# A change to a kernel

A Trainium2 kernel in raw Bass. Each change is traced through the code before it is run; then its result is given, and at the end why.

## The inputs

From the reference program:

~~~python
kernel_name = 'mk_recurrent_d1_jaxref_r8_d548a4'
~~~

The reference program's inputs, by name, type and shape:

~~~text
L0_attn_X: float32 [4, 1024, 128]
L0_attn_Wq: float32 [128, 1024]
L0_attn_Wk: float32 [128, 1024]
L0_attn_Wv: float32 [128, 1024]
L0_attn_Wpost: float32 [1024, 128]
L0_ffn_weight: float32 [128, 128]
L0_ffn_bias: float32 [128]
~~~

## The kernel

This version passes the check below. Parts that the changes do not touch are left out, as marked.

~~~python
from contextlib import ExitStack
import concourse.bass as bass
from concourse import mybir
def gated_attention_kernel(nc, x, wq, wk, wv, wpost, ffn_w, ffn_b, ident_in, eye8_in, out):
    F32, F32R = mybir.dt.float32, mybir.dt.float32r
    ALU, ACT, AX = mybir.AluOpType, mybir.ActivationFunctionType, mybir.AxisListType
    P = 128
    B, S, D = x.shape
    HD = wq.shape[1]
    DH = 64
    HP = HD // (2 * DH)
    NP = B * HP
    NT = B * S // P
    KT = S // P
    HALF = 512
    LN_EPS, Q_EPS, Q_MAX, QB = 1e-5, 1e-30, 7.5, 32
    xn_d = nc.dram_tensor("xn_scratch", (NT, P, D), F32, kind="Internal").ap()
    gate_d = nc.dram_tensor("gate_scratch", (NT, P, D), F32, kind="Internal").ap()
    xT_d = nc.dram_tensor("xT_scratch", (B, P, S), F32, kind="Internal").ap()
    att_d = nc.dram_tensor("att_scratch", (NP, P, S), F32, kind="Internal").ap()
    x_t = x.rearrange("b (t p) d -> p (b t) d", p=P)
# ... lines 22 to 181 stand in the diff
            return n, base + LAST2.index(use)
# ... lines 183 to 189 stand in the diff
        m, c = place(n, use)
        return m * U + (c + 1)
    def reads(n, use):
        m, c = place(n, use)
# ... lines 194 to 202 left out
    with ExitStack() as ctx:
        sb = lambda n, s, d=F32: ctx.enter_context(nc.sbuf_tensor(n, s, d))
        sem = lambda n: ctx.enter_context(nc.semaphore(n))
        w_qk = [sb(f"w_qk{z}", [P, 2, P]) for z in (0, 1)]
        w_v = [sb(f"w_v{z}", [P, P]) for z in (0, 1)]
        xT = [sb(f"xTs{z}", [P, S]) for z in (0, 1)]
        q_hi = [[sb(f"q_hi{z}{h}", [P, S], F32R) for h in (0, 1)] for z in (0, 1)]
# ... lines 210 to 212 left out
        q_hm = [[sb(f"q_hm{z}{h}", [P, S], F32R) for h in (0, 1)] for z in (0, 1)]
        k_hh = [[sb(f"k_hh{z}{h}", [P, S], F32R) for h in (0, 1)] for z in (0, 1)]
        k_l1 = [[sb(f"k_l1{z}{h}", [P, S], F32R) for h in (0, 1)] for z in (0, 1)]
        vals = [sb(f"vals{z}", [P, KT, P]) for z in (0, 1)]
        NPB = 4
        probs = [[sb(f"probs{h}{k}", [P, S]) for k in range(NPB)] for h in (0, 1)]
        psum_t = [sb(f"prob_sum{h}", [P, S]) for h in (0, 1)]
        raw = [sb(f"raw{z}", [P, S]) for z in (0, 1)]
        att = [sb(f"att{z}", [P, S]) for z in (0, 1)]
        inv = sb("inv_sum", [P, S])
        q_raw, k_raw = sb("q_raw", [P, S]), sb("k_raw", [P, S])
        half_maxes = [sb(f"half_maxes{h}", [P, KT, 2]) for h in (0, 1)]
        maxes = [sb(f"maxes{h}", [P, KT]) for h in (0, 1)]
# ... lines 226 to 234 stand in the diff
        xT_loaded = [sem(f"xT_loaded{z}") for z in (0, 1)]
        stacked = [sem(f"stacked{z}") for z in (0, 1)]
        stored = [sem(f"stored{z}") for z in (0, 1)]
        work_filled, work_read = sem("work_filled"), [sem(f"work_read{k}") for k in (0, 1)]
        maxima_ready = [sem(f"maxima_ready{h}") for h in (0, 1)]
        highs_ready, lows_ready = sem("highs_ready"), sem("lows_ready")
        scores_ready = [sem(f"scores_ready{h}") for h in (0, 1)]
        probs_ready = [sem(f"probs_ready{h}") for h in (0, 1)]
        probs_summed = [sem(f"probs_summed{h}") for h in (0, 1)]
        pv_done, acc_read = sem("pv_done"), sem("acc_read")
        inverted, normalised = sem("inverted"), sem("normalised")
        STACKS = 12
        own = [(0, DH), (DH, P)]
        other = [(DH, P), (0, DH)]
        halves = (slice(0, HALF), slice(HALF, S))
        block = ctx.enter_context(nc.Block())
        def above(eng, s, value):
            if type(value) is not int or value > 0:
# ... lines 253 to 258 stand in the diff
        def _(sp):
            def load_w_qk(m, z):
# ... lines 261 to 270 stand in the diff
                    for dst, src in ((q_hl[z][h][a:b, :], q_hi[z][h][a:b, :]), (q_hl[z][h][c:d, :], q_lo[a:b, :]),
# ... lines 272 to 282 stand in the diff
                load_w_qk(m + 2, m)
                sp.wait_ge(highs_ready, 3 * m + 3)
                sp.wait_ge(lows_ready, 3 * m + 3)
                stack(m)
# ... lines 287 to 300 stand in the diff
                    for h in (0, 1):
                        sp.wait_ge(scores_ready[h], n * KT + KT)
                    stack(z)
# ... lines 304 to 314 stand in the diff
                sp.wait_ge(xT_loaded[z], 16 * (NP // 2 + 1 - z))
        @block.tensor
        def _(pe):
            mm = nc.tensor.matmul
            def fill(n, use):
                m, c = place(n, use)
                above(pe, work_read[c % 2], m * (U // 2) + c // 2)
                return work[c % 2]
            def project(n, name, m_round, zm, which):
                pe.wait_ge(wqk_loaded[zm], m_round * 32 + 32)
                pe.wait_ge(xT_loaded[zm], m_round * 16 + 16)
                for half in (0, 1):
                    w = fill(n, (name, half))
                    mm(w[:, :], w_qk[zm][:, which, :], xT[zm][:, halves[half]], start=True, stop=True).then_inc(work_filled, 1)
# ... lines 329 to 342 left out
            def turn(n, h, count):
                w = fill(n, ("turn", h))
                pe.wait_ge(maxima_ready[h], count)
                mm(w[0:KT, 0:P], maxes[h][:, :], ident[:, :], start=True, stop=True).then_inc(work_filled, 1)
            def score_part(z, h, j, part):
                left, right = ((k_hh, q_hl), (k_l1, q_hm))[part]
                for hf in halves:
                    last = mm(scores[h][:, hf], left[z][h][:, j * P:(j + 1) * P], right[z][h][:, hf],
                              start=(part == 0), stop=(part == 1))
                return last
            def score(n, z, h, j):
                above(pe, probs_ready[h], n * KT + j)
                score_part(z, h, j, 0)
                score_part(z, h, j, 1).then_inc(scores_ready[h], 1)
            def first_scores(n, z, ahead1):
# ... lines 358 to 368 stand in the diff
            def weigh(n, z, j, half):
                if half == 0:
                    for h in (0, 1):
                        pe.wait_ge(probs_ready[h], n * KT + j + 1)
# ... lines 373 to 379 left out
                if half == 1:
                    last.then_inc(pv_done, 1)
            def sums(n):
                for h in (0, 1):
                    pe.wait_ge(probs_summed[h], n * (KT - 1))
                for half in (0, 1):
                    w = fill(n, ("den", half))
                    for h in (0, 1):
# ... lines 388 to 406 stand in the diff
                ahead2 = not is_int or n < NP - 2
                pe.wait_ge(stacked[z], i * (16 * STACKS) + 16 * STACKS)
                first_scores(n, z, ahead1)
                for j in range(1, KT):
# ... lines 411 to 413 left out
                    weigh(n, z, j - 1, 0)
                    if j == 1 and (not is_int or n > 0):
                        sums(n)
                    if ahead2 and j == 2:
# ... lines 418 to 423 stand in the diff
                    if ahead1 and not soon:
                        max_scores(n, 1, j, 1 - z)
                    score(n, z, 1, j)
# ... lines 427 to 440 stand in the diff
            def out_of_work(n, name, dst):
                for half in (0, 1):
                    use = (name, half)
                    is_filled(act, n, use)
                    sa.copy(dst[:, halves[half]], work[bank(n, use)][:, :]).then_inc(work_read[bank(n, use)], 1)
            def split_q(n, name, rounds, zm, lows):
# ... lines 447 to 451 left out
                for h in (0, 1):
                    a, b = own[h]
                    sa.copy(q_hi[zm][h][a:b, :], q_raw[a:b, :]).then_inc(highs_ready, 1)
            def split_k(n, name, zm, lows):
                above(act, lows_ready, lows)
                out_of_work(n, name, k_raw)
                for half in (0, 1):
                    is_read(act, n, (name, half))
                sa.copy(k_hi[zm][:, :], k_raw[:, :]).then_inc(highs_ready, 1)
            def copy_v(n, name, zm):
                out_of_work(n, name, vals[zm][:, :, :].rearrange("p t e -> p (t e)"))
# ... lines 463 to 473 stand in the diff
                if j >= NPB:
                    above(act, probs_summed[h], n * (KT - 1) + max(1, j - NPB))
                else:
                    above(act, probs_summed[h], n * (KT - 1) + (j + KT - NPB - (KT - 1)))
                sa.activation(probs[h][j % NPB][:, :], scores[h][:, :], ACT.Exp, scale=DH ** -0.5).then_inc(probs_ready[h], 1)
            def copy_acc(n, z, i):
                act.wait_ge(pv_done, n * KT + KT)
                above(act, normalised, n - 1)
                sa.copy(raw[z][:, :], acc[:, :]).then_inc(acc_read, 1)
            def section(n, z, i):
                is_int = type(n) is int
                ahead1 = not is_int or n < NP - 1
                ahead2 = not is_int or n < NP - 2
                for j in range(KT):
# ... lines 488 to 493 stand in the diff
                        split_k(n, "k", z, n * 3 + 6)
                    if ahead1 and j == 6:
                        copy_v(n, "v", 1 - z)
                    exps(n, z, 1, j)
                copy_acc(n, z, i)
            pairs(act, section)
# ... lines 500 to 506 stand in the diff
                        pool.wait_ge(probs_ready[h], n * KT + j + 1)
                        if j == 1 and (type(n) is not int or n > 0):
                            is_filled(pool, n, ("den", 1))
                        if j > 1:
# ... lines 511 to 517 stand in the diff
            def low(n_highs, dst, raw_in, his, z_other, rounds_other):
                dve.wait_ge(highs_ready, n_highs)
                above(dve, stacked[z_other], rounds_other * (16 * STACKS))
                for hi, (a, b) in his:
                    v.tensor_tensor(dst[a:b, :], raw_in[a:b, :], hi[a:b, :], ALU.subtract).then_inc(lows_ready, 1)
            def maxima(n, h, k):
                for half in (0, 1):
                    use = ("max", h, k, half)
                    is_filled(dve, n, use)
                    v.tensor_reduce(half_maxes[h][:, k, half:half + 1], work[bank(n, use)][:, :], AX.X,
                                    ALU.max).then_inc(work_read[bank(n, use)], 1)
            def join_maxima(n, h):
                for half in (0, 1):
                    is_read(dve, n, ("max", h, KT - 1, half))
                v.tensor_reduce(maxes[h][:, :], half_maxes[h][:, :, :], AX.X, ALU.max).then_inc(maxima_ready[h], 1)
            def max_rows(n, h, zm):
                use = ("turn", h)
                is_filled(dve, n, use)
                w, r = work[bank(n, use)], other[h][0]
                v.tensor_tensor(q_hm[zm][h][r:r + KT, :].rearrange("r (k p) -> r k p", k=KT),
                                w[0:KT, 0:P].unsqueeze(1).broadcast_to([KT, KT, P]),
                                neg_eye[:, :].unsqueeze(2).broadcast_to([KT, KT, P]), ALU.mult).then_inc(work_read[bank(n, use)], 1)
            def invert(n, k):
                if k == 0:
                    for half in (0, 1):
# ... lines 543 to 567 stand in the diff
            low_k(6, 1, 0, 1)
            for k in range(KT):
                for h in (0, 1):
                    maxima(None, h, k)
# ... lines 572 to 574 left out
                max_rows(None, h, 0)
            def section(n, z, i):
                is_int = type(n) is int
# ... lines 578 to 583 stand in the diff
                part = 0
# ... lines 585 to 592 stand in the diff
                        low_q(n * 3 + 8, z, 1 - z, i + 1 + z, heads=(j - 3,))
                    if ahead2 and j == 6:
                        low_k(n * 3 + 9, z, 1 - z, i + 1 + z)
                if ahead1:
                    for h in (0, 1):
# ... lines 598 to 622 stand in the diff
        written = [sem(f"written{z}") for z in (0, 1)]
        block = ctx.enter_context(nc.Block())
        def chunks(eng, body):
            for c in (0, 1):
                body(c, c, 0)
            with eng.Fori(1, NC // 2) as i:
                for z in (0, 1):
# ... lines 630 to 661 stand in the diff
                    for h in range(HP):
                        last = nc.tensor.matmul(pp[z][:, t * D:(t + 1) * D], gel[z][:, h, t * P:(t + 1) * P], wp[:, h, :],
                                                start=(h == 0), stop=(h == HP - 1))
                last.then_inc(post_done, 1)
            chunks(pe, body)
# ... lines 667 to 681 stand in the diff
        @block.gpsimd
        def _(pool):
            def body(c, z, i):
                pool.wait_ge(result_done, c + 1)
                pool.dma_start(out_t[:, bass.ds(c * TC, TC), :], os[z][:, :, :]).then_inc(written[z], 16)
            chunks(pool, body)
            for z in (0, 1):
                pool.wait_ge(written[z], 16 * NC // 2)
# ... lines 690 to 707 left out
~~~

## The check

Each version is built for the chip and then run in the instruction-level simulator with its race detector on. The run must end, and the outputs must be finite and agree with the reference within bounds. A version can fail by a data race, a semaphore race, a deadlock, NaN or inf, wrong values, a read of memory that it has not written, or a refusal by the build. The simulator fills memory that was never written with NaN and refuses most reads of bytes that still belong to an earlier tile. The race detector takes semaphore waits and drains, with what follows from them, as order. Queue order serves between TensorE's matmuls and transposes, except in the row-tile case below; on another engine it does not order a compute instruction's write after an earlier compute instruction's read, whatever the distance. It also counts as data races, when nothing orders them, two engines on one PSUM bank and 32-partition quadrant, reads included; two matmuls from different row tiles of one tiling mode into one bank and quadrant; and two Pool instructions in which different Q7 cores both read or both write the same 16 partitions, the cores being counted from each operand's start partition. A wait on an engine's compute instruction covers its earlier compute instructions. Most reads of SBUF or PSUM bytes last written under another tensor's name are refused, padding included.

## Change 1, to the kernel above

~~~diff
--- before.py
+++ after.py
@@ -22,160 +22,31 @@
     out_t = out.rearrange("b (t p) d -> p (b t) d", p=P)
     xn_t = xn_d.rearrange("t p d -> p t d")
     gate_t = gate_d.rearrange("t p d -> p t d")
-    with ExitStack() as ctx:
-        sb = lambda n, s, d=F32: ctx.enter_context(nc.sbuf_tensor(n, s, d))
-        sem = lambda n: ctx.enter_context(nc.semaphore(n))
-        X = sb("X", [P, NT, D])
-        Y = sb("Y", [P, NT + 1, D])
-        T1 = sb("T1", [P, NT + 1, D])
-        T2 = sb("T2", [P, NT + 1, D])
-        T3 = sb("T3", [P, NT + 1, D])
-        xT = sb("xT", [P, NT * D])
-        dT = sb("dT", [P, (NT + 1) * D])
-        ident = sb("ident", [P, P])
-        bias = sb("bias", [P, D])
-        st = sb("st", [P, 6, NT])
-        bmax = sb("bmax", [P, (NT + 1) * D // QB])
-        brec = sb("brec", [P, (NT + 1) * D // QB])
-        ps = ctx.enter_context(nc.psum_tensor("ps", [P, 8, HALF], F32))
-        x_loaded, w_loaded, c_loaded = sem("x_loaded"), sem("w_loaded"), sem("c_loaded")
-        dve_step = sem("dve_step")
-        var_ready, root_ready = sem("var_ready"), sem("root_ready")
-        xn_ready, quant_ready = sem("xn_ready"), sem("quant_ready")
-        bank_filled, bank_read = sem("bank_filled"), sem("bank_read")
-        gate_pre, gate_ready = sem("gate_pre"), sem("gate_ready")
-        saved = sem("saved")
-        NG = (NT + 3) // 4
-        block = ctx.enter_context(nc.Block())
-        @block.sync
-        def _(sp):
-            sp.dma_start(X[:, :, :], x_t).then_inc(x_loaded, 16)
-            sp.dma_start(Y[:, NT, :], ffn_w).then_inc(w_loaded, 16)
-            sp.dma_start(ident[:, :], ident_in).then_inc(c_loaded, 16)
-            sp.dma_start(bias[:, :], ffn_b.rearrange("(a d) -> a d", a=1).broadcast_to([P, D])).then_inc(c_loaded, 16)
-            sp.wait_ge(xn_ready, 1)
-            sp.dma_start(xn_t, Y[:, 0:NT, :]).then_inc(saved, 16)
-            sp.wait_ge(bank_read, NG)
-            sp.dma_start(xT_d.rearrange("b p s -> p b s"),
-                         xT[:, :].rearrange("p (b s) -> p b s", b=B)).then_inc(saved, 16)
-            sp.wait_ge(gate_ready, NG)
-            sp.dma_start(gate_t, T1[:, 0:NT, :]).then_inc(saved, 16)
-            sp.wait_ge(saved, 48)
-        @block.vector
-        def _(dve):
-            n_steps = [0]
-            def chained(ins):
-                n_steps[0] += 1
-                ins.then_inc(dve_step, 1)
-                dve.wait_ge(dve_step, n_steps[0])
-            v = nc.vector
-            Xc, Sq = T1[:, 0:NT, :], T2[:, 0:NT, :]
-            mean, var, root, r, t = (st[:, k, :] for k in range(5))
-            wide = lambda a: a.unsqueeze(2).broadcast_to([P, NT, D])
-            dve.wait_ge(x_loaded, 16)
-            chained(v.tensor_reduce(mean, X[:, :, :], AX.X, ALU.add))
-            chained(v.tensor_scalar(mean, mean, 1.0 / D, None, ALU.mult))
-            chained(v.tensor_tensor(Xc, X[:, :, :], wide(mean), ALU.subtract))
-            chained(v.tensor_tensor(Sq, Xc, Xc, ALU.mult))
-            chained(v.tensor_reduce(var, Sq, AX.X, ALU.add))
-            v.tensor_scalar(var, var, 1.0 / D, LN_EPS, ALU.mult, ALU.add).then_inc(var_ready, 1)
-            dve.wait_ge(root_ready, 1)
-            chained(v.reciprocal(r, root))
-            chained(v.tensor_tensor(t, r, r, ALU.mult))
-            chained(v.tensor_tensor(t, t, var, ALU.mult))
-            chained(v.tensor_scalar(t, t, -0.5, 1.5, ALU.mult, ALU.add))
-            chained(v.tensor_tensor(r, r, t, ALU.mult))
-            v.tensor_tensor(Y[:, 0:NT, :], Xc, wide(r), ALU.mult).then_inc(xn_ready, 1)
-            dve.wait_ge(xn_ready, 1)
-            for g in range(NG):
-                dve.wait_ge(bank_filled, g + 1)
-                v.tensor_copy(xT[:, g * HALF:(g + 1) * HALF], ps[:, g % 8, :]).then_inc(bank_read, 1)
-            NBk = (NT + 1) * D // QB
-            bl = lambda a: a.rearrange("p t (c q) -> p (t c) q", q=QB)
-            sc = bmax[:, :].unsqueeze(2).broadcast_to([P, NBk, QB])
-            q, s_, c = bl(T1[:, :, :]), bl(T2[:, :, :]), bl(T3[:, :, :])
-            dve.wait_ge(w_loaded, 16)
-            chained(v.tensor_reduce(bmax[:, :], bl(Y[:, :, :]), AX.X, ALU.max, apply_absolute_value=True))
-            chained(v.tensor_scalar(bmax[:, :], bmax[:, :], 1.0 / Q_MAX, Q_EPS, ALU.mult, ALU.max))
-            chained(v.reciprocal(brec[:, :], bmax[:, :]))
-            chained(v.tensor_tensor(q, bl(Y[:, :, :]), brec[:, :].unsqueeze(2).broadcast_to([P, NBk, QB]), ALU.mult))
-            chained(v.tensor_tensor(c, q, q, ALU.mult))
-            chained(v.tensor_scalar(s_, c, 4.0, None, ALU.is_ge))
-            chained(v.tensor_scalar(c, c, 16.0, 2.0, ALU.is_ge, ALU.mult))
-            chained(v.tensor_tensor(s_, c, s_, ALU.add))
-            chained(v.tensor_scalar(s_, s_, 1.0, 0.0625, ALU.add, ALU.mult))
-            BIG = 1.5 * 2.0 ** 24
-            chained(v.scalar_tensor_tensor(c, s_, BIG, q, ALU.mult, ALU.add))
-            chained(v.scalar_tensor_tensor(c, s_, -BIG, c, ALU.mult, ALU.add))
-            chained(v.tensor_tensor(q, q, c, ALU.subtract))
-            chained(v.tensor_tensor(q, q, s_, ALU.add))
-            chained(v.scalar_tensor_tensor(q, q, 0.0, s_, ALU.is_le, ALU.mult))
-            chained(v.scalar_tensor_tensor(c, q, -2.0, c, ALU.mult, ALU.add))
-            v.tensor_tensor(c, c, sc, ALU.mult).then_inc(quant_ready, 1)
-            for g in range(NG + 1):
-                dve.wait_ge(bank_filled, NG + g + 1)
-                n = D if g == 0 else HALF
-                at = NT * D if g == 0 else (g - 1) * HALF
-                v.tensor_copy(dT[:, at:at + n], ps[:, (NG + g) % 8, 0:n]).then_inc(bank_read, 1)
-            for g in range(NG):
-                dve.wait_ge(c_loaded, 32)
-                dve.wait_ge(bank_filled, 2 * NG + 1 + g + 1)
-                v.tensor_tensor(T2[:, 4 * g:4 * g + 4, :],
-                                ps[:, (2 * NG + 1 + g) % 8, :].rearrange("p (t d) -> p t d", d=D),
-                                bias[:, :].unsqueeze(1).broadcast_to([P, 4, D]), ALU.add).then_inc(gate_pre, 1)
-        @block.scalar
-        def _(act):
-            act.wait_ge(var_ready, 1)
-            nc.scalar.activation(st[:, 2, :], st[:, 1, :], ACT.Sqrt).then_inc(root_ready, 1)
-            for g in range(NG):
-                act.wait_ge(gate_pre, g + 1)
-                nc.scalar.activation(T1[:, 4 * g:4 * g + 4, :], T2[:, 4 * g:4 * g + 4, :], ACT.Silu).then_inc(gate_ready, 1)
-        @block.tensor
-        def _(pe):
-            pe.wait_ge(c_loaded, 32)
-            pe.wait_ge(xn_ready, 1)
-            for g in range(NG):
-                if g >= 8:
-                    pe.wait_ge(bank_read, g - 7)
-                for k in range(4):
-                    last = nc.tensor.transpose(ps[:, g % 8, k * D:(k + 1) * D], Y[:, 4 * g + k, :], ident[:, :])
-                last.then_inc(bank_filled, 1)
-            pe.wait_ge(quant_ready, 1)
-            for g in range(NG + 1):
-                pe.wait_ge(bank_read, NG + g - 7)
-                for k in range(1 if g == 0 else 4):
-                    tile = NT if g == 0 else 4 * (g - 1) + k
-                    last = nc.tensor.transpose(ps[:, (NG + g) % 8, k * D:(k + 1) * D], T3[:, tile, :], ident[:, :])
-                last.then_inc(bank_filled, 1)
-            for g in range(NG):
-                pe.wait_ge(bank_read, max(2 * NG + 1 + g - 7, NG + 1 + g + 1))
-                u = 2 * NG + 1 + g
-                for k in range(4):
-                    tile = 4 * g + k
-                    last = nc.tensor.matmul(ps[:, u % 8, k * D:(k + 1) * D], dT[:, tile * D:(tile + 1) * D],
-                                            dT[:, NT * D:(NT + 1) * D], start=True, stop=True)
-                last.then_inc(bank_filled, 1)
     FULL = []
     for j in range(KT):
         FULL += [("max", 0, j, 0), ("max", 0, j, 1)]
         if j in (1, 2, 4, 6):
             what = {1: "den", 2: "q", 4: "k", 6: "v"}[j]
             FULL += [(what, 0), (what, 1)]
+        FULL += {3: [("turn_x",)], 5: [("ffn",)]}.get(j, [])
         FULL += [("max", 1, j, 0), ("max", 1, j, 1)]
     FULL += [("turn", 0), ("turn", 1)]
-    FIRST = [(what, half) for what in ("q0", "k0", "v0", "q1", "k1") for half in (0, 1)]
+    FIRST = [("x", 0, 0), ("x", 0, 1)]
+    FIRST += [(what, half) for what in ("q0", "k0", "v0", "q1", "k1") for half in (0, 1)]
+    FIRST += [("x", b, half) for b in range(1, B) for half in (0, 1)]
     FIRST += [("max", h, k, half) for k in range(KT) for h in (0, 1) for half in (0, 1)]
-    FIRST += [("turn", 0), ("turn", 1)]
+    FIRST += [("turn", 0), ("turn", 1), ("w",)]
     U = len(FULL)
     LAST2 = [u for u in FULL if u[0] not in ("q", "k")]
-    LAST1 = [("den", 0), ("den", 1)]
-    assert U % 2 == 0 and len(FIRST) % 2 == 0
+    LAST1 = [("den", 0), ("den", 1), ("turn_x",), ("ffn",)]
+    BEHIND = set(LAST1)
+    assert U % 2 == 0 and len(BEHIND) % 2 == 0
     def place(n, use):
         if n is None:
             return 0, FIRST.index(use)
         if type(n) is int and n == 0:
-            return 0, len(FIRST) + [u for u in FULL if u[0] != "den"].index(use)
-        base = len(FIRST) - 2
+            return 0, len(FIRST) + [u for u in FULL if u not in BEHIND].index(use)
+        base = len(FIRST) - len(BEHIND)
         if type(n) is not int or n < NP - 2:
             return n, base + FULL.index(use)
         if n == NP - 2:
@@ -183,7 +54,7 @@
         base += (NP - 2) * U + len(LAST2)
         if n == NP - 1:
             return 0, base + LAST1.index(use)
-        return 0, base + len(LAST1) + use[1]
+        return 0, base + len(LAST1) + LAST1.index(use)
     def bank(n, use):
         return place(n, use)[1] % 2
     def filled(n, use):
@@ -226,9 +97,37 @@
         ident = sb("ident2", [P, P])
         ones = sb("ones", [P, DH])
         neg_eye = sb("neg_eye", [KT, KT])
+        NB = S // P
+        tiles = lambda a: a[:, :].rearrange("p (t d) -> p t d", d=D)
+        x_in = [tiles(probs[0][b]) for b in range(B)]
+        centred = [tiles(probs[1][b]) for b in range(B)]
+        squares = [tiles(a) for a in (*raw, *att)]
+        xn = [tiles(a) for a in (*psum_t, inv)] + [vals[1][:, :, :]]
+        xT_out = (*raw, *att)
+        stats = sb("stats", [P, 5, B, NB])
+        QBK = D // QB
+        xn_in = [sb(f"xn_in{z}", [P, D]) for z in (0, 1)]
+        ffn_in = sb("ffn_in", [P, D])
+        exponent = sb("exponent", [P, 1])
+        quant = [sb(f"quant{z}", [P, D]) for z in (0, 1)]
+        tmp = [sb(f"quant_tmp{k}", [P, D]) for k in (0, 1)]
+        blk_max, blk_inv = sb("blk_max", [P, NT + 1, QBK]), sb("blk_inv", [P, NT + 1, QBK])
+        ffn_wq = sb("ffn_wq", [P, D])
+        ffn_wT = sb("ffn_wT", [P, D])
+        quant_T = sb("quant_T", [P, D])
+        bias = sb("bias", [P, D])
+        gate = [sb(f"gate{z}", [P, D]) for z in (0, 1)]
         work = [ctx.enter_context(nc.psum_tensor(f"work{k}", [P, HALF], F32)) for k in (0, 1)]
         scores = [ctx.enter_context(nc.psum_tensor(f"scores{h}", [P, S], F32)) for h in (0, 1)]
         acc = ctx.enter_context(nc.psum_tensor("acc", [P, S], F32))
+        x_loaded = [sem(f"x_loaded{b}") for b in range(B)]
+        ffn_w_loaded, ln_step, squared = sem("ffn_w_loaded"), sem("ln_step"), sem("squared")
+        centred_ready, var_ready, root_ready = sem("centred_ready"), sem("var_ready"), sem("root_ready")
+        xn_ready, ln_saved = sem("xn_ready"), sem("ln_saved")
+        blocks_inv_ready = sem("blocks_inv_ready")
+        tile_loaded = [sem(f"tile_loaded{z}") for z in (0, 1)]
+        quant_step = sem("quant_step")
+        gate_stored = [sem(f"gate_stored{z}") for z in (0, 1)]
         consts_loaded, consts_set = sem("consts_loaded"), sem("consts_set")
         wqk_loaded = [sem(f"wqk_loaded{z}") for z in (0, 1)]
         wv_loaded = [sem(f"wv_loaded{z}") for z in (0, 1)]
@@ -253,6 +152,8 @@
                 eng.wait_ge(s, value)
         def is_read(eng, n, use):
             above(eng, work_read[bank(n, use)], reads(n, use))
+        Q_STEPS = 10
+        N_SET = 14
         def is_filled(eng, n, use):
             eng.wait_ge(work_filled, filled(n, use))
         @block.sync
@@ -261,10 +162,12 @@
                 hp = m % HP
                 sp.dma_start(w_qk[z][:, 0, :], wq[:, bass.ds(hp * P, P)]).then_inc(wqk_loaded[z], 16)
                 sp.dma_start(w_qk[z][:, 1, :], wk[:, bass.ds(hp * P, P)]).then_inc(wqk_loaded[z], 16)
-            def load_w_v_xT(m, z):
-                hp = m % HP
-                sp.dma_start(w_v[z][:, :], wv[:, bass.ds(hp * P, P)]).then_inc(wv_loaded[z], 16)
+            def load_w_v(m, z):
+                sp.dma_start(w_v[z][:, :], wv[:, bass.ds((m % HP) * P, P)]).then_inc(wv_loaded[z], 16)
+            def load_xT(m, z):
                 sp.dma_start(xT[z][:, :], xT_d[bass.ds((m % NP) // HP, 1), :, :].rearrange("a p s -> (a p) s")).then_inc(xT_loaded[z], 16)
+            def load_tile(t, z):
+                sp.dma_start(xn_in[z][:, :], xn_d[bass.ds(t, 1), :, :].rearrange("a p d -> (a p) d")).then_inc(tile_loaded[z], 16)
             def stack(z):
                 for h in (0, 1):
                     (a, b), (c, d) = own[h], other[h]
@@ -272,11 +175,27 @@
                                      (k_hh[z][h][a:b, :], k_hi[z][a:b, :]), (k_hh[z][h][c:d, :], k_hi[z][a:b, :]),
                                      (q_hm[z][h][a:b, :], q_hi[z][h][a:b, :]), (k_l1[z][h][a:b, :], k_lo[a:b, :])):
                         sp.dma_start(dst.bitcast(F32), src.bitcast(F32)).then_inc(stacked[z], 16)
+            for b in range(B):
+                sp.dma_start(x_in[b], x[b].rearrange("(t p) d -> p t d", p=P)).then_inc(x_loaded[b], 16)
             sp.dma_start(ident[:, :], ident_in).then_inc(consts_loaded, 16)
             sp.dma_start(neg_eye[:, :], eye8_in).then_inc(consts_loaded, 16)
+            sp.dma_start(bias[:, :], ffn_b.rearrange("(a d) -> a d", a=1).broadcast_to([P, D])).then_inc(consts_loaded, 16)
+            sp.dma_start(ffn_in[:, :], ffn_w).then_inc(ffn_w_loaded, 16)
             for m in (0, 1):
                 load_w_qk(m, m)
-                load_w_v_xT(m, m)
+                load_w_v(m, m)
+            for b in range(B):
+                sp.wait_ge(xn_ready, b + 1)
+                sp.dma_start(xn_d[b * NB:(b + 1) * NB, :, :].rearrange("t p d -> p t d"), xn[b]).then_inc(ln_saved, 16)
+                for half in (0, 1):
+                    is_read(sp, None, ("x", b, half))
+                if b == 0:
+                    for z in (0, 1):
+                        sp.dma_start(xT[z][:, :], xT_out[0][:, :]).then_inc(xT_loaded[z], 16)
+                sp.dma_start(xT_d[b, :, :], xT_out[b][:, :]).then_inc(ln_saved, 16)
+            sp.wait_ge(ln_saved, 32 * B)
+            for z in (0, 1):
+                load_tile(z, z)
             for m in (0, 1):
                 for half in (0, 1):
                     is_read(sp, None, (f"k{m}", half))
@@ -287,14 +206,19 @@
                 if m == 0:
                     for half in (0, 1):
                         is_read(sp, None, ("v0", half))
-                    load_w_v_xT(2, 0)
+                    load_w_v(2, 0)
+                    load_xT(2, 0)
             def section(n, z, i):
                 if type(n) is not int or n < NP - 4:
                     is_filled(sp, n, ("k", 1))
                     load_w_qk(n + 4, z)
                 if type(n) is not int or n < NP - 3:
                     is_filled(sp, n, ("v", 1))
-                    load_w_v_xT(n + 3, 1 - z)
+                    load_w_v(n + 3, 1 - z)
+                    load_xT(n + 3, 1 - z)
+                if type(n) is not int or n > 0:
+                    is_read(sp, n, ("ffn",))
+                    sp.dma_start(gate_d[bass.ds(n - 1, 1), :, :].rearrange("a p d -> (a p) d"), gate[1 - z][:, :]).then_inc(gate_stored[1 - z], 16)
                 if type(n) is not int or n < NP - 2:
                     sp.wait_ge(highs_ready, n * 3 + 9)
                     sp.wait_ge(lows_ready, n * 3 + 9)
@@ -304,11 +228,17 @@
                 if type(n) is not int or n > 0:
                     sp.wait_ge(normalised, n)
                     sp.dma_start(att_d[bass.ds(n - 1, 1), :, :].rearrange("a p s -> (a p) s"), att[1 - z][:, :]).then_inc(stored[1 - z], 16)
+                if type(n) is not int or n < NP - 2:
+                    sp.wait_ge(quant_step, n * Q_STEPS + (Q_STEPS + 1))
+                    load_tile(n + 2, z)
             pairs(sp, section)
             sp.wait_ge(normalised, NP)
             sp.dma_start(att_d[NP - 1, :, :], att[(NP - 1) % 2][:, :]).then_inc(stored[1], 16)
+            is_read(sp, NP, ("ffn",))
+            sp.dma_start(gate_d[NP - 1, :, :], gate[(NP - 1) % 2][:, :]).then_inc(gate_stored[1], 16)
             for z in (0, 1):
                 sp.wait_ge(stored[z], 16 * NP // 2)
+                sp.wait_ge(gate_stored[z], 16 * NP // 2)
             for z in (0, 1):
                 sp.wait_ge(wqk_loaded[z], 32 * (NP // 2 + 1))
                 sp.wait_ge(wv_loaded[z], 16 * (NP // 2 + 1 - z))
@@ -358,11 +288,10 @@
                 for h in (0, 1):
                     above(pe, probs_ready[h], n * KT)
                     score_part(z, h, 0, 0)
-                for h in (0, 1):
-                    is_read(pe, None if type(n) is int and n == 0 else n - 1, ("turn", h))
                 if ahead1:
                     pe.wait_ge(highs_ready, n * 3 + 6)
                 for h in (0, 1):
+                    is_read(pe, None if type(n) is int and n == 0 else n - 1, ("turn", h))
                     score_part(z, h, 0, 1).then_inc(scores_ready[h], 1)
                     if ahead1:
                         max_scores(n, h, 0, 1 - z)
@@ -388,19 +317,40 @@
                         a, b = own[h]
                         last = mm(w[a:b, :], ones[:, :], psum_t[h][:, halves[half]], start=True, stop=True, tile_position=(0, a))
                     last.then_inc(work_filled, 1)
-            pe.wait_ge(consts_loaded, 32)
-            pe.wait_ge(consts_set, 1)
+            def transpose_x(b):
+                pe.wait_ge(xn_ready, b + 1)
+                for half in (0, 1):
+                    w = fill(None, ("x", b, half))
+                    for t in range(NB // 2):
+                        last = nc.tensor.transpose(w[:, t * P:(t + 1) * P], xn[b][:, half * NB // 2 + t, :], ident[:, :])
+                    last.then_inc(work_filled, 1)
+            def turn_quantised(n, z1):
+                w = fill(n, ("turn_x",))
+                pe.wait_ge(quant_step, n * Q_STEPS + Q_STEPS)
+                nc.tensor.transpose(w[:, 0:P], quant[z1][:, :], ident[:, :]).then_inc(work_filled, 1)
+            def ffn(n):
+                w = fill(n, ("ffn",))
+                is_read(pe, n, ("turn_x",))
+                mm(w[:, 0:D], quant_T[:, :], ffn_wT[:, :], start=True, stop=True).then_inc(work_filled, 1)
+            pe.wait_ge(consts_loaded, 48)
+            transpose_x(0)
+            pe.wait_ge(consts_set, N_SET)
             project(None, "q0", 0, 0, 0)
             project(None, "k0", 0, 0, 1)
             project_v(None, "v0", 0, 0)
             project(None, "q1", 0, 1, 0)
             project(None, "k1", 0, 1, 1)
+            for b in range(1, B):
+                transpose_x(b)
             pe.wait_ge(highs_ready, 3)
             for k in range(KT):
                 for h in (0, 1):
                     max_scores(None, h, k, 0)
             for h in (0, 1):
                 turn(None, h, 1)
+            w = fill(None, ("w",))
+            pe.wait_ge(quant_step, Q_STEPS)
+            nc.tensor.transpose(w[:, 0:P], ffn_wq[:, :], ident[:, :]).then_inc(work_filled, 1)
             def section(n, z, i):
                 is_int = type(n) is int
                 ahead1 = not is_int or n < NP - 1
@@ -418,6 +368,10 @@
                         project(n, "q", i + 1, z, 0)
                     if ahead2 and j == 4:
                         project(n, "k", i + 1, z, 1)
+                    if j == 3 and (not is_int or n > 0):
+                        turn_quantised(n, 1 - z)
+                    if j == 5 and (not is_int or n > 0):
+                        ffn(n)
                     if ahead1 and j == 6:
                         project_v(n, "v", i + z, 1 - z)
                     soon = j in (1, 2, 4, 6)
@@ -427,14 +381,15 @@
                     if ahead1 and soon:
                         max_scores(n, 1, j, 1 - z)
                     weigh(n, z, j - 1, 1)
+                if ahead1:
+                    for h in (0, 1):
+                        turn(n, h, n + 2)
                 weigh(n, z, KT - 1, 0)
-                if ahead1:
-                    turn(n, 0, n + 2)
                 weigh(n, z, KT - 1, 1)
-                if ahead1:
-                    turn(n, 1, n + 2)
             pairs(pe, section)
             sums(NP)
+            turn_quantised(NP, (NP - 1) % 2)
+            ffn(NP)
         @block.scalar
         def _(act):
             sa = nc.scalar
@@ -463,11 +418,36 @@
             def copy_sums(n):
                 above(act, normalised, n - 1)
                 out_of_work(n, "den", inv)
+            def square(b):
+                act.wait_ge(centred_ready, b + 1)
+                sa.activation(squares[b], centred[b], ACT.Square).then_inc(squared, 1)
+            def root(b):
+                act.wait_ge(var_ready, b + 1)
+                sa.activation(stats[:, 2, b, :], stats[:, 1, b, :], ACT.Sqrt).then_inc(root_ready, 1)
+            def copy_xT(b):
+                for half in (0, 1):
+                    use = ("x", b, half)
+                    is_filled(act, None, use)
+                    w = bank(None, use)
+                    sa.copy(xT_out[b][:, halves[half]], work[w][:, :]).then_inc(work_read[w], 1)
+            def copy_square(n, use, dst):
+                is_filled(act, n, use)
+                w = bank(n, use)
+                sa.copy(dst[:, :], work[w][:, 0:P]).then_inc(work_read[w], 1)
+            for b in range(B):
+                square(b)
+                if b == 2:
+                    copy_xT(0)
+                root(b)
             for m in (0, 1):
                 split_q(None, f"q{m}", 0, m, 3 * m - 1)
                 split_k(None, f"k{m}", m, 3 * m)
                 if m == 0:
                     copy_v(None, "v0", 0)
+            for b in range(1, B):
+                copy_xT(b)
+            copy_square(None, ("w",), ffn_wT)
+            act.wait_ge(ln_saved, 32 * B)
             def exps(n, z, h, j):
                 act.wait_ge(scores_ready[h], n * KT + j + 1)
                 above(act, pv_done, n * KT + (j - NPB + 1))
@@ -488,6 +468,8 @@
                     exps(n, z, 0, j)
                     if j == 1 and (not is_int or n > 0):
                         copy_sums(n)
+                    if j == 3 and (not is_int or n > 0):
+                        copy_square(n, ("turn_x",), quant_T)
                     if ahead2 and j == 2:
                         split_q(n, "q", i + 1, z, n * 3 + 5)
                     if ahead2 and j == 4:
@@ -500,7 +482,23 @@
             copy_sums(NP)
         @block.gpsimd
         def _(pool):
-            pool.wait_ge(consts_set, 1)
+            gp = nc.gpsimd
+            gp.memset(ones[:, :], 1.0).then_inc(consts_set, 1)
+            n_set = 1
+            for z in (0, 1):
+                for h in (0, 1):
+                    c, d = other[h]
+                    for a, value in ((q_hi[z][h], 0.0), (q_hm[z][h], 0.0), (k_l1[z][h], 1.0)):
+                        pool.wait_ge(consts_set, n_set)
+                        gp.memset(a[c:d, :].bitcast(F32), value).then_inc(consts_set, 1)
+                        n_set += 1
+            gp.memset(exponent[:, :].bitcast(mybir.dt.int32), 0x7F800000).then_inc(consts_set, 1)
+            pool.wait_ge(ln_saved, 32 * B)
+            def normalise(n, z1, stores_before):
+                pool.wait_ge(inverted, n * KT)
+                pool.wait_ge(acc_read, n)
+                above(pool, stored[z1], stores_before * 16)
+                gp.tensor_tensor(att[z1][:, :], raw[z1][:, :], inv[:, :], ALU.mult).then_inc(normalised, 1)
             def section(n, z, i):
                 for j in range(1, KT):
                     for h in (0, 1):
@@ -511,7 +509,10 @@
                             pool.wait_ge(probs_summed[h], n * (KT - 1) + (j - 1))
                         first = probs[h][0][:, :] if j == 1 else psum_t[h][:, :]
                         nc.gpsimd.tensor_tensor(psum_t[h][:, :], first, probs[h][j % NPB][:, :], ALU.add).then_inc(probs_summed[h], 1)
+                if type(n) is not int or n > 0:
+                    normalise(n, 1 - z, i - 1 + z)
             pairs(pool, section)
+            normalise(NP, (NP - 1) % 2, NP // 2 - 1)
         @block.vector
         def _(dve):
             v = nc.vector
@@ -543,25 +544,87 @@
                         is_read(dve, n, ("den", half))
                 c = slice(k * P, (k + 1) * P)
                 v.reciprocal(inv[:, c], inv[:, c]).then_inc(inverted, 1)
-            def normalise(n, z1, stores_before):
-                dve.wait_ge(inverted, n * KT)
-                dve.wait_ge(acc_read, n)
-                above(dve, stored[z1], stores_before * 16)
-                v.tensor_tensor(att[z1][:, :], raw[z1][:, :], inv[:, :], ALU.mult).then_inc(normalised, 1)
-            v.memset(ones[:, :], 1.0)
-            for z in (0, 1):
-                for h in (0, 1):
-                    c, d = other[h]
-                    v.memset(q_hi[z][h][c:d, :].bitcast(F32), 0.0)
-                    v.memset(q_hm[z][h][c:d, :].bitcast(F32), 0.0)
-                    last = v.memset(k_l1[z][h][c:d, :].bitcast(F32), 1.0)
-            last.then_inc(consts_set, 1)
-            dve.wait_ge(consts_set, 1)
-            dve.wait_ge(consts_loaded, 32)
+            def quantise(before, part, src, q, tile_no):
+                blocks = lambda a: a[:, :].rearrange("p (c q) -> p c q", q=QB)
+                wide = lambda a: a[:, tile_no, :].rearrange("p a c -> p (a c)").unsqueeze(2).broadcast_to([P, QBK, QB])
+                word = lambda a: a.bitcast(mybir.dt.int32)
+                done = [before + (0, 3, 6)[part]]
+                def step(ins):
+                    ins.then_inc(quant_step, 1)
+                    done[0] = done[0] + 1
+                    dve.wait_ge(quant_step, done[0])
+                h, g = (t[:, :] for t in tmp)
+                BIG = 1.5 * 2.0 ** 24
+                if part == 0:
+                    step(v.tensor_tensor(blocks(q), blocks(src), wide(blk_inv), ALU.mult))
+                    step(v.tensor_tensor(word(h), word(q[:, :]), word(exponent[:, :]).broadcast_to([P, D]), ALU.bitwise_and))
+                    step(v.tensor_scalar(h, h, 1.0, 0.0625, ALU.max, ALU.mult))
+                if part == 1:
+                    step(v.scalar_tensor_tensor(g, h, BIG, q[:, :], ALU.mult, ALU.add))
+                    step(v.scalar_tensor_tensor(g, h, -BIG, g, ALU.mult, ALU.add))
+                    step(v.tensor_tensor(q[:, :], q[:, :], g, ALU.subtract))
+                if part == 2:
+                    step(v.tensor_tensor(q[:, :], q[:, :], h, ALU.add))
+                    step(v.scalar_tensor_tensor(q[:, :], q[:, :], 0.0, h, ALU.is_le, ALU.mult))
+                    step(v.scalar_tensor_tensor(g, q[:, :], -2.0, g, ALU.mult, ALU.add))
+                    step(v.tensor_tensor(blocks(q), g.rearrange("p (c q) -> p c q", q=QB), wide(blk_max), ALU.mult))
+            def gate_argument(n, z1, stores_before):
+                use = ("ffn",)
+                is_filled(dve, n, use)
+                above(dve, gate_stored[z1], stores_before * 16)
+                w = bank(n, use)
+                v.tensor_tensor(gate[z1][:, :], work[w][:, 0:D], bias[:, :], ALU.add).then_inc(work_read[w], 1)
+            n_steps = [0]
+            def chained(ins):
+                n_steps[0] += 1
+                ins.then_inc(ln_step, 1)
+                dve.wait_ge(ln_step, n_steps[0])
+            wide = lambda a: a.unsqueeze(2).broadcast_to([P, NB, D])
+            def centre(b):
+                mean = stats[:, 0, b, :]
+                dve.wait_ge(x_loaded[b], 16)
+                chained(v.tensor_reduce(mean, x_in[b], AX.X, ALU.add))
+                chained(v.tensor_scalar(mean, mean, 1.0 / D, None, ALU.mult))
+                v.tensor_tensor(centred[b], x_in[b], wide(mean), ALU.subtract).then_inc(centred_ready, 1)
+            def variance(b):
+                var = stats[:, 1, b, :]
+                dve.wait_ge(squared, b + 1)
+                chained(v.tensor_reduce(var, squares[b], AX.X, ALU.add))
+                v.tensor_scalar(var, var, 1.0 / D, LN_EPS, ALU.mult, ALU.add).then_inc(var_ready, 1)
+            def scale_rows(b):
+                var, root, r, t = (stats[:, k, b, :] for k in (1, 2, 3, 4))
+                dve.wait_ge(root_ready, b + 1)
+                chained(v.reciprocal(r, root))
+                chained(v.tensor_tensor(t, r, r, ALU.mult))
+                chained(v.tensor_tensor(t, t, var, ALU.mult))
+                chained(v.tensor_scalar(t, t, -0.5, 1.5, ALU.mult, ALU.add))
+                chained(v.tensor_tensor(r, r, t, ALU.mult))
+                v.tensor_tensor(xn[b], centred[b], wide(r), ALU.mult).then_inc(xn_ready, 1)
+            centre(0)
+            for b in range(B):
+                variance(b)
+                if b + 1 < B:
+                    centre(b + 1)
+                scale_rows(b)
+            dve.wait_ge(consts_loaded, 48)
+            dve.wait_ge(xn_ready, B)
+            for b in range(B):
+                v.tensor_reduce(blk_max[:, b * NB:(b + 1) * NB, :].rearrange("p t c -> p (t c)"),
+                                xn[b].rearrange("p t (c q) -> p (t c) q", q=QB), AX.X, ALU.max,
+                                apply_absolute_value=True)
+            dve.wait_ge(ffn_w_loaded, 16)
+            chained(v.tensor_reduce(blk_max[:, NT, :], ffn_in[:, :].rearrange("p (c q) -> p c q", q=QB), AX.X, ALU.max,
+                                    apply_absolute_value=True))
+            chained(v.tensor_scalar(blk_max[:, :, :], blk_max[:, :, :], 1.0 / Q_MAX, Q_EPS, ALU.mult, ALU.max))
+            v.reciprocal(blk_inv[:, :, :], blk_max[:, :, :]).then_inc(blocks_inv_ready, 1)
             def low_q(n_highs, zm, zo, ro, heads=(0, 1)):
                 low(n_highs, q_lo, q_raw, [(q_hi[zm][h], own[h]) for h in heads], zo, ro)
             def low_k(n_highs, zm, zo, ro):
                 low(n_highs, k_lo, k_raw, [(k_hi[zm], (0, P))], zo, ro)
+            dve.wait_ge(blocks_inv_ready, 1)
+            dve.wait_ge(consts_set, N_SET)
+            for part in range(3):
+                quantise(0, part, ffn_in, ffn_wq, slice(NT, NT + 1))
             low_q(2, 0, 1, 0)
             low_k(3, 0, 1, 0)
             low_q(5, 1, 0, 1)
@@ -578,6 +641,7 @@
                 ahead1 = not is_int or n < NP - 1
                 ahead2 = not is_int or n < NP - 2
                 prior = not is_int or n > 0
+                tile_n = slice(n, n + 1) if is_int else bass.ds(n, 1)
                 if ahead1:
                     maxima(n, 0, 0)
                     maxima(n, 1, 0)
@@ -585,8 +649,15 @@
                 for j in range(1, KT):
                     if ahead1:
                         maxima(n, 0, j)
+                    if j == 1:
+                        dve.wait_ge(tile_loaded[z], i * 16 + 16)
+                        quantise(n * Q_STEPS + Q_STEPS, 0, xn_in[z], quant[z], tile_n)
+                        quantise(n * Q_STEPS + Q_STEPS, 1, xn_in[z], quant[z], tile_n)
+                    if prior and j == 5:
+                        gate_argument(n, 1 - z, i - 1 + z)
+                    if ahead1:
                         maxima(n, 1, j)
-                    for k in range({1: 0, 3: 2, 5: 2}.get(j, 1) if prior else 0):
+                    for k in range({2: 2, 3: 1, 4: 1, 5: 2, 6: 2}.get(j, 0) if prior else 0):
                         invert(n, part)
                         part += 1
                     if ahead2 and j in (3, 4):
@@ -598,25 +669,27 @@
                         join_maxima(n, h)
                     for h in (0, 1):
                         max_rows(n, h, 1 - z)
-                if prior:
-                    normalise(n, 1 - z, i - 1 + z)
+                quantise(n * Q_STEPS + Q_STEPS, 2, xn_in[z], quant[z], tile_n)
             pairs(dve, section)
             for k in range(KT):
                 invert(NP, k)
-            normalise(NP, (NP - 1) % 2, NP // 2 - 1)
+            gate_argument(NP, (NP - 1) % 2, NP // 2 - 1)
     with ExitStack() as ctx:
         sb = lambda n, s, d=F32: ctx.enter_context(nc.sbuf_tensor(n, s, d))
         sem = lambda n: ctx.enter_context(nc.semaphore(n))
         TC = HALF // P
         NC = NT // TC
-        CPB = S // HALF
-        att = [sb(f"att_in{z}", [P, HP, HALF]) for z in (0, 1)]
+        NL = 4
+        HL = HP // NL
+        assert S == 2 * HALF
+        att_in = [sb(f"att_in{z}", [P, HP, HALF]) for z in (0, 1)]
         gel = [sb(f"gelu{z}", [P, HP, HALF]) for z in (0, 1)]
         wp = sb("wp", [P, HP, D])
-        xs, xns, gs, os = ([sb(f"{n}{z}", [P, TC, D]) for z in (0, 1)] for n in ("x_in", "xn_in", "gate_in", "res"))
+        gate_in, gate_out = sb("gate_in", [P, NT, D]), sb("gate_out", [P, NT, D])
+        xs, xns, os = ([sb(f"{n}{z}", [P, TC, D]) for z in (0, 1)] for n in ("x_res", "xn_res", "res"))
         pp = [ctx.enter_context(nc.psum_tensor(f"post{z}", [P, HALF], F32)) for z in (0, 1)]
-        wp_loaded = sem("wp_loaded")
-        att_loaded = [sem(f"att_loaded{z}") for z in (0, 1)]
+        wp_loaded, gate_loaded, gate_done = sem("wp_loaded"), sem("gate_loaded"), sem("gate_done")
+        att_loaded = [[sem(f"att_loaded{z}{k}") for k in range(NL)] for z in (0, 1)]
         rest_loaded = [sem(f"rest_loaded{z}") for z in (0, 1)]
         gelu_done, post_done, result_done = sem("gelu_done"), sem("post_done"), sem("result_done")
         res_step = sem("res_step")
@@ -630,32 +703,38 @@
                     body(i * 2 + z, z, i)
         @block.sync
         def _(sp):
-            sp.dma_start(wp[:, :, :], wpost.rearrange("(h p) d -> p h d", p=P)).then_inc(wp_loaded, 16)
+            sp.dma_start(gate_in[:, :, :], gate_t).then_inc(gate_loaded, 16)
             def body(c, z, i):
-                if type(c) is not int:
-                    sp.wait_ge(gelu_done, c * 2 - 2)
-                sp.dma_start(att[z][:, :, :],
-                             att_d[bass.ds(i * HP, HP), :, z * HALF:(z + 1) * HALF].rearrange("h p s -> p h s")).then_inc(att_loaded[z], 16)
+                for k in range(NL):
+                    if type(c) is not int:
+                        sp.wait_ge(gelu_done, c * NL + (k + 1 - 2 * NL))
+                    sp.dma_start(att_in[z][:, k * HL:(k + 1) * HL, :],
+                                 att_d[bass.ds(i * HP + k * HL, HL), :, z * HALF:(z + 1) * HALF].rearrange("h p s -> p h s")
+                                 ).then_inc(att_loaded[z][k], 16)
+                if type(c) is int and c == 0:
+                    sp.dma_start(wp[:, :, :], wpost.rearrange("(h p) d -> p h d", p=P)).then_inc(wp_loaded, 16)
                 if type(c) is not int:
                     sp.wait_ge(result_done, c - 1)
-                for dst, src in ((xs, x_t), (xns, xn_t), (gs, gate_t)):
+                for dst, src in ((xs, x_t), (xns, xn_t)):
                     sp.dma_start(dst[z][:, :, :], src[:, bass.ds(c * TC, TC), :]).then_inc(rest_loaded[z], 16)
             chunks(sp, body)
         @block.scalar
         def _(act):
+            act.wait_ge(gate_loaded, 16)
+            nc.scalar.activation(gate_out[:, :, :], gate_in[:, :, :], ACT.Silu).then_inc(gate_done, 1)
             def body(c, z, i):
-                act.wait_ge(att_loaded[z], i * 16 + 16)
                 if type(c) is not int:
                     act.wait_ge(post_done, c - 1)
-                for k in (0, 1):
-                    hs = slice(k * HP // 2, (k + 1) * HP // 2)
-                    nc.scalar.activation(gel[z][:, hs, :], att[z][:, hs, :], ACT.Gelu).then_inc(gelu_done, 1)
+                for k in range(NL):
+                    act.wait_ge(att_loaded[z][k], i * 16 + 16)
+                    hs = slice(k * HL, (k + 1) * HL)
+                    nc.scalar.activation(gel[z][:, hs, :], att_in[z][:, hs, :], ACT.Gelu).then_inc(gelu_done, 1)
             chunks(act, body)
         @block.tensor
         def _(pe):
             pe.wait_ge(wp_loaded, 16)
             def body(c, z, i):
-                pe.wait_ge(gelu_done, c * 2 + 2)
+                pe.wait_ge(gelu_done, c * NL + NL)
                 if type(c) is not int:
                     pe.wait_ge(result_done, c - 1)
                 for t in range(TC):
@@ -667,15 +746,16 @@
         @block.vector
         def _(dve):
             v = nc.vector
+            dve.wait_ge(gate_done, 1)
             def body(c, z, i):
                 dve.wait_ge(post_done, c + 1)
-                dve.wait_ge(rest_loaded[z], i * 48 + 48)
+                dve.wait_ge(rest_loaded[z], i * 32 + 32)
                 if type(c) is not int:
                     dve.wait_ge(written[z], i * 16)
                 o = os[z][:, :, :]
                 v.tensor_tensor(o, pp[z][:, :].rearrange("p (t d) -> p t d", d=D), xns[z][:, :, :], ALU.add).then_inc(res_step, 1)
                 dve.wait_ge(res_step, c * 2 + 1)
-                v.tensor_tensor(o, o, gs[z][:, :, :], ALU.mult).then_inc(res_step, 1)
+                v.tensor_tensor(o, o, gate_out[:, bass.ds(c * TC, TC), :], ALU.mult).then_inc(res_step, 1)
                 dve.wait_ge(res_step, c * 2 + 2)
                 v.tensor_tensor(o, o, xs[z][:, :, :], ALU.add).then_inc(result_done, 1)
             chunks(dve, body)
~~~

### Trace

1. Hunks in order.
 - Lines 22-191: the separate LayerNorm/FFN phase goes. FULL gains ("turn_x",) at j=3 and ("ffn",) at j=5; FIRST gains "x" and "w" uses; LAST1 becomes den, den, turn_x, ffn.
 - Buffers: x, centred, squares, xn alias probs, raw, att, psum_t, inv, vals[1]; new quant, tmp, gate, ffn_wT, quant_T, bias and new semaphores.
 - SP: loads x, bias, ffn_w; stores xn and xT; load_tile per section; gate stores.
 - PE: transpose_x, turn_quantised, ffn, "w" transpose, turns moved before weigh(KT-1).
 - ACT: square, root, copy_xT, copy_square.
 - Pool: 14 memsets, normalise moved here. DVE: LayerNorm, quantise in three parts, gate_argument.
 - Last phase: att_in in NL=4 pieces, gate Silu done once, wp loaded later.

2. Work-bank numbering. With KT=8, FULL has 32 max, 8 den/q/k/v, turn_x, ffn and 2 turns: U=44. FIRST has 2+10+6+32+2+1=53 uses for B=4. n=0 takes 40 uses at 53..92; n=1 starts at 44+49=93. The base 53-4=49 agrees. In `above(pe, work_read[c % 2], m * (U // 2) + c // 2)`, c//2 counts earlier uses on that parity, odd base included. The numbering is continuous.

3. PE order against FULL: at j=3 `turn_quantised(n, 1 - z)` sits after the h=0 maxima and before the h=1 maxima, as in FULL; ffn at j=5 likewise. For n=NP-1 the uses are den, den, turn_x, ffn; for NP, `sums(NP)`, `turn_quantised(NP, (NP - 1) % 2)`, `ffn(NP)`, placed at `base + len(LAST1) + LAST1.index(use)`. Same order.

4. Pool memsets: 1 + 12 + 1 = 14 = N_SET. Can the unwaited `exponent` memset meet another Q7 mapping? The last looped memset has z=1, h=1, `other[1]` = (0, 64), so its start partition is 0, as is exponent's; before it `pool.wait_ge(consts_set, n_set)` with n_set=12 covers the rest. Core numbers match. The value 0x7F800000 is 255·2^23, exact in fp32.

5. LayerNorm ordering. `scale_rows(b)` reads centred[b] on the same engine that wrote it. DVE's wait on squared b+1 passes through ACT's wait on centred_ready b+1, so the write is complete. ACT overwrites squares[0] (raw[0]) in `copy_xT(0)`, after `is_filled(act, None, use)`, which follows PE's `xn_ready` 1, which follows variance(0). Ordered. The later writers of raw and att wait `ln_saved` at 32*B = 128 on ACT and Pool, the total of eight stores. psum_t is read by DVE's block maxima; Pool's first write follows probs_ready, scores, stacked and lows_ready, all after `blocks_inv_ready`.

6. Startup cycle? SP waits for copy_xT(1..3), which ACT issues after split_k of m=1. That split waits lows_ready 3, given by low_q(2) and low_k(3) without any stacking. SP then stacks 0, and low_q(5) proceeds. ACT's "w" copy needs the later maxima, by which time SP has moved on. No cycle.

7. quantise. The ffn weight takes steps 1..10. Tile n starts at 10n+10; parts 0, 1, 2 start at +0, +3, +6 and end at 10n+20. PE at section n waits 10n+10, the end of tile n-1. SP reloads xn_in[z] at 10n+11, after the only step reading src. quant[z] is rewritten in section n after gate_argument of section n-1, which follows ffn and so the transpose of tile n-2. The scale max(2^e,1)/16 gives 1, 2, 4 sixteenths as the old comparisons did.

8. normalise on Pool. Inverts per section are 2+1+1+2+2 = 8 = KT, so `inverted` reaches n*KT in section n; acc_read n comes from section n-1. ACT's overwrites of inv and raw wait normalised n-1. gate stores: n=3 (i=1, z=1) stores gate[0], earlier count 1 = i-1+z; n=4 (i=2, z=0) gate[1], earlier count 1. Ordered.

9. quant_T and turn_x in a middle section, say n=5. PE: `nc.tensor.transpose(...).then_inc(work_filled, 1)` for turn_x; ACT at j=3: `copy_square(n, ("turn_x",), quant_T)`, which increments work_read; PE at j=5: `is_read(pe, n, ("turn_x",))`, then the matmul. A producer, a reader and a wait are all there.

10. The same for the tail, n=NP. Who performs the turn_x copy there? PE runs `turn_quantised(NP, ...)`; its quant_step wait, NP*10+10, is met by tile NP-1. Then `ffn(NP)` executes `is_read(pe, n, ("turn_x",))`. ACT after `pairs(act, section)` has only `copy_sums(NP)`: the hunk there shows `copy_sums(NP)` followed directly by `@block.gpsimd`, and its seven old lines are all printed, so no hidden line fits. The section's copy_square calls stop at n=NP-1, which serve tile NP-2.

11. Can the count be met otherwise? Tail uses are den0, den1, turn_x, ffn. turn_x shares its bank with den0; the wait asks for one read beyond den0's. No later use on that bank is read by anyone; the ffn use is on the other bank, and its reader, DVE's `gate_argument(NP, ...)`, itself waits for ffn's fill. DVE's tail otherwise has only `invert(NP, k)`, which increments `inverted`. The count stays one short for ever.

12. Consequence: PE stops at the ffn(NP) wait; DVE stops in gate_argument at `is_filled`; SP stops at `is_read(sp, NP, ("ffn",))`. The block never ends. This is schedule-independent.

13. Remaining places, briefly. Last phase: gelu_done waits c*4+4 on PE, and c*4+k-7 on SP for reuse of piece k two chunks earlier; rest_loaded drops to 32 with two loads. gate_out is guarded by gate_done 1. PSUM in the middle phase is 2+4+2 = 8 banks. Some lines of the middle phase are left out; none of them stands in ACT's tail.

14. Weighing: numbering, aliases and Pool moves close by the waits quoted. The missing ACT read of the tail turn_x is certain on every schedule and precedes any output. The forecast is a hang after the last section, with PE, DVE and SP waiting on a work_read increment nobody issues.

Verdict before the run: it deadlocks (chance of passing: 3 in 100).

### Result

The version deadlocked.

~~~text
DeadlockException: Deadlock detected!
simulate(): machine quiescent with 9 timeline(s) still parked — deadlock:
  The program has branches, so an instruction said to be still to come may never run.
  Core 0: PE is stuck at I-2068 (Matmult, kernel.py:334): work_read1 (Sem132) is 707 and must be >= 708. Everything found on this core that adds to it has run; DVE I-4233 (TensorTensor, kernel.py:538) is the last in program order.
  Core 0: SP is stuck at I-371 (DMACopy, kernel.py:238): work_read0 (Sem131) is 708 and must be >= 709. DVE I-4290 (TensorTensor, kernel.py:576) would add 1, but comes 1 instruction after I-4289, where DVE is stuck.
  Core 0: ACT is stuck at I-4297 (EventSemaphore, just before kernel.py:724): barrier_Pool_Activation_PE_DVE_SP_release (Sem97) is 0 and must be >= 1. PL I-4306 (EventSemaphore, just before kernel.py:766) would add 4, but comes 1 instruction after I-4305, where PL is stuck; 1 more instruction would add to it.
  Core 0: DVE is stuck at I-4289 (EventSemaphore, just before kernel.py:576): work_filled (Sem130) is 1416 and must be >= 1417. PE I-2068 (Matmult, kernel.py:334) would add 1, but PE is stuck at it.
  Core 0: PL is stuck at I-4305 (EventSemaphore, just before kernel.py:766): barrier_Pool_Activation_PE_DVE_SP_gather (Sem96) is 1 and must be >= 4. SP I-4302 (Drain, just before kernel.py:706) would add 1, but comes 7 instructions after I-371, where SP is stuck; 6 more instructions would add to it.
~~~

## Trying a fix

Steps 10 to 12 found this fault. PE is stuck at the tail `ffn(NP)` matmul with work_read1 at 707 of 708, because ACT lacks the turn_x copy. DVE's work_filled 1416 of 1417 and SP's work_read0 708 of 709 follow. ACT must copy after `copy_sums(NP)`.

~~~diff
--- before.py
+++ after.py
@@ -481,4 +481,5 @@
             pairs(act, section)
             copy_sums(NP)
+            copy_square(NP, ("turn_x",), quant_T)
         @block.gpsimd
         def _(pool):
~~~

The added copy waits for the tail turn_x fill, writes `quant_T` and supplies the missing increment on its bank, so PE, then DVE, then SP can finish. Its fill wait also covers the earlier `ffn` matmul that reads `quant_T`. No semaphore count or buffer changes elsewhere. The remaining risk is a race or wrong value that the hang hid, mainly in the final phase, whose printed waits agree. Chance of passing: 88 in 100.

The patched version passed the check.

The run confirms that the check ends without a race or wrong values once ACT makes the tail copy; the patched version was not run on a chip. The patch cures the fault: the copy frees PE and also gives the tail `ffn(NP)` the last tile's transpose. It gives up nothing of the change, and the code shows no other place to mend: DVE's and SP's tails already have their calls.

## Why change 1 failed

The deciding rule comes from the code: a wait for a count needs every increment that it counts, and each work-bank use behind such a wait needs a reader that runs. Before the change the tail's uses were the two den halves, which `copy_sums(NP)` read. A chip would hang too (not run); the Trainium skill's page on debugging hangs lists an unsatisfiable set of semaphore waits as a cause.

The trace in hindsight. Step 10 decided it, and the patched version bears it out. Step 11's bank account recounts correctly: with NP = 32 the tail's den0 is use 1413 and its turn_x 1415, both on bank 1, while ffn, use 1416, lies on bank 0. Step 12's three stops match the message.

Step 14 is false in "PE, DVE and SP waiting on a work_read increment nobody issues": DVE waits on `work_filled`, and SP's missing increment has an issuer, DVE's tail `gate_argument`, which is blocked. Only PE's increment has none.

The printed counts are consistent with step 2's 53 and 44 at NP = 32, though they do not fix the two numbers separately. KT=8 follows from `assert S == 2 * HALF`, while B=4 and NP = 32 follow from the printed input shapes. No second fault was named, and the run showed none.

To carry over. When a software-pipelined change adds a handoff inside a loop and one engine repeats it after the loop for the last item, check that every other engine in that handoff has its tail call too, and count the shared semaphore to its last wait.
